# A change to a kernel

A Trainium2 kernel in raw Bass. Each change is traced through the code before it is run; then its result is given, and at the end why.

## The inputs

The reference program's inputs, by name, type and shape:

~~~text
L0_attn_x: float32 [32, 256, 128]
L0_attn_Wq: float32 [128, 128]
L0_attn_bq: float32 [128]
L0_attn_Wk: float32 [128, 128]
L0_attn_bk: float32 [128]
L0_attn_Wv: float32 [128, 128]
L0_attn_bv: float32 [128]
L0_attn_Wo: float32 [128, 128]
L0_attn_bo: float32 [128]
L0_attn_prior_lambda: float32 []
L0_ffn_gate_w: float32 [12, 128]
L0_ffn_expert_bias: float32 [12]
L0_ffn_w1: float32 [8, 256, 128]
L0_ffn_w2: float32 [8, 128, 256]
~~~

## The kernel

This version passes the check below. Parts that the changes do not touch are left out, as marked.

~~~python
from contextlib import ExitStack
import concourse.bass as bass
from concourse import mybir
F32 = mybir.dt.float32
F32R = mybir.dt.float32r
BF16 = mybir.dt.bfloat16
I32 = mybir.dt.int32
ALU = mybir.AluOpType
ACT = mybir.ActivationFunctionType
AX = mybir.AxisListType
P = 128
def wait(eng, sem, value):
    if not (isinstance(value, int) and value <= 0):
        eng.wait_ge(sem, value)
def alone(eng, waits_met):
    eng.sem_inc(waits_met, 1)
# ... lines 17 to 21 left out
def build(nc, x, wq, bq, wk, bk, wv, bv, wo, bo, lam, gate, ebias, w1, w2, ident, tri, prior, out, reach):
    N, D = x.shape
    E = gate.shape[1]
    FE = w1.shape[1] // 256
    L = prior.shape[0]
# ... lines 27 to 34 left out
    SEG = ((0, 8), (8, 8), (16, 16), (32, 16), (48, 16), (0, 16), (16, 16), (32, 16), (48, 8), (56, 8))
    NSEG = len(SEG)
    HALF = 5
    TS = max(n for _, n in SEG)
    GS = 256
    groups = [(2 * n * P + FE * (GS - 1)) // GS for _, n in SEG]
# ... lines 41 to 50 left out
        total = [0]
        for c in counts:
            total.append(total[-1] + c)
        return total
    G0 = through(groups)
# ... lines 56 to 61 stand in the diff
    def added(b, step, q, t0, t1, each=1):
        for i, t in enumerate(range(t0, t1)):
            ADDS.setdefault((b, step + i // each), []).append((q, t))
    added(-1, 2, 0, 4, 8)
    for j in range(4):
# ... lines 67 to 69 left out
    for b, t0, t1 in ((13, 0, 2), (14, 2, 6), (15, 6, 10), (16, 10, 14), (17, 14, 16)):
        added(b, 0, 3, t0, t1)
    for b, t0, t1 in ((18, 0, 4), (19, 4, 6), (20, 6, 8), (21, 8, 10), (22, 10, 12), (23, 12, 14), (24, 14, 16)):
        added(b, 0, 4, t0, t1)
    for b, t0, t1 in ((24, 0, 2), (25, 2, 6), (26, 6, 10), (27, 10, 14), (28, 14, 16)):
        added(b, 2 if b == 24 else 0, 5, t0, t1)
    added(29, 4, 6, 0, 8, 2)
    added(30, 4, 6, 8, 16, 2)
    def plan(nxt):
        if not nxt:
            return {}
        nk = SEG[nxt][1] // 4
        f = 7 + nk if nk == 4 else 8
        at = {"stats": (0, 1, 2, 3)[:nk], "moments": (1, 3)[:nk // 2], "norm": (3, 4, 6, 7)[:nk],
# ... lines 84 to 89 stand in the diff
                plans.setdefault(g, []).append((what, i))
        return plans
    def landed(q):
        return sum(32 * SEG[i][1] for i in range(q % 2, q + 1, 2))
    assert D == P and FE * 256 == w1.shape[1] and KT == 2 and G * J == H and E == 12 and FE == 8
    sizes = sorted(set(groups))
    xg_all = {(n, i): nc.dram_tensor(f"xg{n}_{i}", (n * GS, 2 * D), BF16).ap() for n in sizes for i in range(2)}
    yg_all = {(n, i): nc.dram_tensor(f"yg{n}_{i}", (n * GS + 16, D), F32).ap() for n in sizes for i in range(2)}
# ... lines 98 to 100 left out
    with ExitStack() as ctx:
        def sb(name, shape, dt=F32):
            return ctx.enter_context(nc.sbuf_tensor(name, shape, dt))
        def sem(name):
            return ctx.enter_context(nc.semaphore(name))
        x_all = sb("x_all", [P, TILES * D])
        big = sb("big", [P, 2 * TS * D])
        w1_f = big[:, 0:FE * 256].rearrange("p (e f) -> p e f", f=256)
        w2_f = big[:, FE * 256:].rearrange("p (e f) -> p e f", f=2 * D)
        y_back = big[:].rearrange("p (t c d) -> p t c d", c=2, d=D)
# ... lines 111 to 114 left out
        ident_f = sb("ident_f", [P, P])
# ... lines 116 to 119 left out
        zeros = sb("zeros", [P, 2 * D], BF16)
# ... lines 121 to 123 left out
        stats = sb("stats", [P, TS, 6])
        meanvar = sb("meanvar", [P, TS, 2])
        var_eps = sb("var_eps", [P, TS])
        rstd = sb("rstd", [P, TS])
        xn = sb("xn", [P, TS, D])
        xs = sb("xs", [P, 2, TS, 2 * D], BF16)
# ... lines 130 to 146 left out
        w_zero = sb("w_zero", [P, TS])
        z_gain = sb("z_gain", [P, TS])
        z_scale = sb("z_scale", [P, 2, TS])
        z_bias = sb("z_bias", [P, 2, TS])
# ... lines 151 to 183 left out
        bv_b = sb("bv_b", [P, D])
        bo_b = sb("bo_b", [P, D])
# ... lines 186 to 194 left out
        a_xn = sb("a_xn", [P, KT, D])
# ... lines 196 to 207 left out
        o_n = sb("o_n", [P, KT, D])
        o_hi = sb("o_hi", [P, L], BF16)
        o_lo = sb("o_lo", [P, L], BF16)
        bo_parts = sb("bo_parts", [P, D], BF16)
        three_rows = sb("three_rows", [P, P], BF16)
        banks = ctx.enter_context(nc.psum_tensor("banks", [P, 8, 512], F32))
        x_in = [sem(f"x_in{s}") for s in range(HALF)]
        consts_in, w1_in, w2_in, gate_in, attn_in = (
            sem("consts_in"), sem("w1_in"), sem("w2_in"), sem("gate_in"), sem("attn_in"))
        zero_in = {k: sem(f"zero_in{k[0]}_{k[1]}") for k in xg_all}
        out_stored = sem("out_stored")
        pool_set, dve_set, pool_split, ffn_ready, tri_ready, attn_ready, attn_pool_ready = (
# ... lines 220 to 226 stand in the diff
            "owners_ready slots_ready zero_ready zero_added").split()}
        C = {n: sem(f"c_{n}") for n in (
            "up_done hi_ready lo_ready down_done y_ready").split()}
        scattered = [sem(f"scattered{i}") for i in range(2)]
        cols_in = [sem(f"cols_in{i}") for i in range(RX)]
        y_out = [sem(f"y_out{i}") for i in range(RY)]
        gathered = [sem(f"gathered{t}") for t in range(TS)]
        kq_in = [sem(f"kq_in{i}") for i in range(2)]
        kq_out = sem("kq_out")
        combined = sem("combined")
        A = {n: sem(f"a_{n}") for n in (
# ... lines 238 to 242 left out
        def tile_cols(t, n=1):
            return x_all[:, bass.ds(t * D, n * D)]
        block = ctx.enter_context(nc.Block())
        @block.sync
        def _(sp):
            x_tiles = x.rearrange("(n p) d -> p n d", p=P)
            xv = x_all[:].rearrange("p (n d) -> p n d", d=D)
            def load_x(q):
                t0, nt = SEG[q]
                sp.dma_start(xv[:, t0:t0 + nt, :], x_tiles[:, t0:t0 + nt, :]).then_inc(x_in[q], 16)
            load_x(0)
            sp.dma_start(ident_f[:], ident).then_inc(consts_in, 16)
# ... lines 255 to 271 left out
            sp.dma_start(bv_b[:], bv.broadcast_to([P, D])).then_inc(attn_in, 16)
            sp.dma_start(bo_b[:], bo.broadcast_to([P, D])).then_inc(attn_in, 16)
# ... lines 274 to 280 left out
            def load_cols(q, g):
                n = G0[q] + g
                if g == 0:
                    sp.wait_ge(scattered[q % 2], landed(q))
                wait(sp, C["up_done"], n + 1 - RX)
                sp.dma_start_transpose(x_cols[:, n % RX], xg[q][g * GS:(g + 1) * GS, :]).then_inc(cols_in[n % RX], 16)
            def store_y(q, g):
# ... lines 288 to 292 left out
                rows = yg[q][g * GS:(g + 1) * GS, :]
                sp.dma_start(rows.rearrange("(p j) d -> p (j d)", p=P),
                             y_rows[:, n % RY].rearrange("p j d -> p (j d)")).then_inc(y_out[n % RY], 16)
            def store_out(q):
                t0, nt = SEG[q]
                sp.wait_ge(combined, T0[q + 1])
                sp.dma_start(out_tiles[:, t0:t0 + nt, :], xv[:, t0:t0 + nt, :]).then_inc(out_stored, 16)
# ... lines 300 to 309 left out
            def keep_rows(b):
# ... lines 311 to 313 left out
                for part, rows in enumerate((kq_hi, kq_lo)):
                    sp.dma_start(kq_kept[:, 2 * part:2 * part + 2, :], rows[:]).then_inc(kq_out, 16)
# ... lines 316 to 347 left out
            sp.wait_ge(out_stored, 16 * (NSEG - HALF))
        U, Y, GR, TF = (0, 1), (2, 3), 4, 7
        ST, MX, PV, M = (0, 1), (2, 3, 4), 5, (6, 7)
        RK = 256
        @block.tensor
        def _(pe):
            def turn_tokens(q, k):
                m = K0[q] + k
# ... lines 356 to 362 stand in the diff
                wait(pe, R["xtf_ready"], m + 1)
                if k == 0:
                    wait(pe, R["ranks_read"], q)
                for t in range(4):
                    mm = pe.matmul(banks[:, GR, bass.ts(4 * k + t, E)], xt_f[:, k % 2, bass.ts(t, P)], gate_t[:],
                                   start=True, stop=True)
                mm.then_inc(R["gate_done"], 1)
            def count_ranks(q):
                nt = SEG[q][1]
# ... lines 372 to 374 left out
                pe.matmul(banks[:, GR, RK:RK + nt * E], tri_h[:], chosen[:, 0:nt * E], start=True, stop=False,
                          skip_group_check=True)
                for k in range(1, nt + 1):
                    mm = pe.matmul(banks[:, GR, RK + k * E:RK + (nt + 1) * E], ones_h[:],
                                   chosen[:, 0:(nt + 1 - k) * E], start=False, stop=k == nt, skip_group_check=True)
                mm.then_inc(R["ranked_done"], 1)
            def route(q):
                nk = SEG[q][1] // 4
                for k in range(nk):
                    turn_tokens(q, k)
                    if k >= 1:
                        gate_logits(q, k - 1)
                gate_logits(q, nk - 1)
                count_ranks(q)
# ... lines 389 to 393 left out
            def up(q, g, e):
                n = G0[q] + g
                pe.wait_ge(cols_in[n % RX], 16 * (n // RX + 1))
                wait(pe, C["hi_ready"], n - 1)
                hi, lo = x_cols[:, n % RX, 0, :], x_cols[:, n % RX, 1, :]
                for c in range(2):
                    o = banks[:, U[n % 2], bass.ts(c, GS)]
                    w_hi = w_all[:, bass.ds(e + c * P, P)]
                    w_lo = w_all[:, bass.ds(e + 256 + c * P, P)]
                    pe.matmul(o, w_hi, hi, start=True, stop=False)
                    pe.matmul(o, w_hi, lo, start=False, stop=False)
                    mm = pe.matmul(o, w_lo, hi, start=False, stop=True)
                mm.then_inc(C["up_done"], 1)
            def down(q, g, e):
# ... lines 408 to 410 left out
                for c in range(2):
                    w_hi = w_all[:, bass.ds(e + 512 + c * P, P)]
                    w_lo = w_all[:, bass.ds(e + 768 + c * P, P)]
                    for j in range(2):
# ... lines 415 to 419 left out
                        mm = pe.matmul(o, h_lo[:, n % 4, cols], w_hi, start=False, stop=c == 1, skip_group_check=True)
                mm.then_inc(C["down_done"], 1)
            def experts(q, nxt=None, b=None):
                ng = groups[q]
                at = plan(nxt)
# ... lines 425 to 452 left out
            def banks_back(q, nxt=None):
                pe.wait_ge(C["hi_ready"], G0[q + 1])
                pe.wait_ge(C["y_ready"], G0[q + 1])
                if nxt:
                    pe.wait_ge(R["xtf_ready"], K0[nxt + 1])
                    pe.wait_ge(R["ranks_read"], nxt + 1)
            pe.wait_ge(consts_in, 32)
            pe.wait_ge(gate_in, 32)
            def turn_tokens_of(b):
# ... lines 462 to 464 left out
                for t in range(KT):
                    mm = pe.transpose(banks[:, M[0], bass.ts(t, P)], a_xn[:, t, :], ident_f[:])
                mm.then_inc(A["xn_turned"], 1)
            def project(b):
                wait(pe, A["xt_ready"], b + 1)
                for which, w_hi, w_lo in ((0, wq_hi, wq_lo), (1, wk_hi, wk_lo)):
# ... lines 471 to 473 left out
                    mm = pe.matmul(o, w_lo[:], a_xt_hi[:], start=False, stop=True)
                mm.then_inc(A["kq_done"], 1)
# ... lines 476 to 508 left out
            def prior_to_scores(b, u0):
                for u in (u0, u0 + 1):
                    for r in range(4):
                        mm = add_band(ST[u % 2], u % 8 // 4, r)
                    mm.then_inc(A["st_done"], 1)
            def prior_to_raws(rb, v0):
                for v in (v0, v0 + 1):
                    for r in range(4):
                        mm = add_band(MX[(16 * rb + v) % 3], v % 8 // 4, r)
                    mm.then_inc(A["raw_done"], 1)
            def weighted(b, par, w):
# ... lines 520 to 526 left out
                for j in range(J):
                    mm = pe.matmul(banks[32 * j:32 * j + 32, PV, bass.ts(k, L)],
# ... lines 529 to 531 left out
                mm.then_inc(A["pv_done"], 1)
            def turn_cols(b, par, gp):
                wait(pe, A["cols_ready"], 2 * b + gp + 1)
                o = banks[:, M[1], :].bitcast(BF16)
                for k in range(2):
                    for qt in range(KT):
                        mm = pe.transpose(o[:, bass.ts(2 * k + qt, P)],
                                          max_cols[:, gp, k, qt].rearrange("p j c -> p (j c)"), ident_h[:])
                mm.then_inc(A["cols_turned"], 1)
            def turn(b, par, ahead=True, main=True, behind=True):
                nxt = 1 - par
                for s in range(8):
# ... lines 544 to 553 left out
                    if s == 1:
                        if behind:
                            weighted(b - 1, nxt, 7)
                        if ahead:
                            wait(pe, A["xt_ready"], b + 2)
                            wait(pe, A["shift_ready"], 2 * b + 1)
                            for t in range(KT):
# ... lines 561 to 563 left out
                                mm = pe.matmul(o, a_xt_lo[:, bass.ts(t, P)], wv_hi[:], start=False, stop=True)
                            mm.then_inc(A["v_done"], 1)
# ... lines 566 to 577 left out
                    if s == 4:
                        if main:
                            weighted(b, par, 2)
                        if behind:
# ... lines 582 to 584 left out
                            for qt in range(KT):
# ... lines 586 to 588 left out
                                for g in range(G):
                                    mm = pe.transpose(banks[:, M[1 - qt], bass.ts(g, P)],
                                                      ot_sb[:, g, bass.ts(qt, P)], ident_f[:])
                                mm.then_inc(A["ot_turned"], 1)
                    if s == 5:
                        if main:
                            weighted(b, par, 3)
                        if behind:
                            wait(pe, A["o_ready"], b)
                            for t in range(KT):
                                mm = pe.transpose(banks[:, M[1], bass.ts(t, P)], o_n[:, 1 - t, :], ident_f[:])
                            mm.then_inc(A["on_turned"], 1)
                    if s == 6:
                        if main:
                            weighted(b, par, 4)
                        if behind:
                            wait(pe, A["o_ready2"], b)
                            for t in range(KT):
# ... lines 607 to 610 left out
                                mm = pe.matmul(o, o_lo[:, bass.ts(t, P)], wo_hi[:], start=False, stop=True)
                            mm.then_inc(A["proj_done"], 1)
# ... lines 613 to 630 left out
            for b in range(1, NBATCH - 1):
                if b in PHASES:
                    q, nxt = PHASES[b]
# ... lines 634 to 642 left out
        def _(act):
            def token_cols(q, k):
# ... lines 645 to 647 left out
                act.activation(xt_f[:, k % 2, :], banks[:, TF, :], ACT.Copy).then_inc(R["xtf_ready"], 1)
# ... lines 649 to 653 left out
            def route(q):
                for k in range(SEG[q][1] // 4):
                    token_cols(q, k)
                weigh(q)
# ... lines 658 to 664 left out
            def silu(q, g):
# ... lines 666 to 671 left out
                act.activation(by_parity(h_hi[:, n % 4, :]), u, ACT.Silu).then_inc(C["hi_ready"], 1)
# ... lines 673 to 678 left out
            def experts(q, nxt=None, zero=()):
                ng = groups[q]
                at = plan(nxt)
# ... lines 682 to 705 left out
            def token_cols_of(b):
                wait(act, A["xn_turned"], b + 1)
                wait(act, A["v_done"], b)
                act.activation(a_xt_hi[:], banks[:, M[0], 0:L], ACT.Copy).then_inc(A["xt_hi_ready"], 1)
# ... lines 710 to 716 left out
            def turn(b, par, ahead=True, main=True, behind=True, zero=0):
                for s in range(8):
                    if s == 2 and behind:
                        wait(act, A["pv_done"], 8 * b)
                        wait(act, A["ot_turned"], 2 * b - 2)
                        act.activation(ot_sb[:, 2:4, :].rearrange("p g c -> p (g c)"),
                                       banks[:, PV, :], ACT.Copy).then_inc(A["ot_ready"], 1)
                    if s == 6 and main:
                        wait(act, A["pv_done"], 8 * b + 4)
                        wait(act, A["ot_turned"], 2 * b)
                        act.activation(ot_sb[:, 0:2, :].rearrange("p g c -> p (g c)"),
                                       banks[:, PV, :], ACT.Copy).then_inc(A["ot_ready"], 1)
                    for u in (2 * s, 2 * s + 1):
                        if main:
# ... lines 731 to 733 left out
                            act.activation(probs[:, q % 2, u % 4, :], banks[:, ST[u % 2], :],
                                           ACT.Exp).then_inc(A["exp_done"], 1)
                    if zero:
                        for c in range(SEG[zero][1] // 8):
                            add_zero_expert(zero, s * (SEG[zero][1] // 8) + c)
# ... lines 739 to 742 left out
                    if s == 5 and behind:
                        wait(act, A["on_turned"], b)
                        wait(act, A["proj_done"], b - 1)
                        act.activation(o_hi[:], banks[:, M[1], 0:L], ACT.Copy).then_inc(A["o_hi_ready"], 1)
# ... lines 747 to 757 left out
            route(9)
# ... lines 759 to 761 left out
        def _(pool):
# ... lines 763 to 768 left out
            pool.iota(first_slot[:], pattern=[[GS, NG]], base=0, channel_multiplier=0,
                      allow_small_or_imprecise_dtypes=True)
            pool.iota(rank[:], pattern=[[-1, E]], base=E, channel_multiplier=0,
                      allow_small_or_imprecise_dtypes=True).then_inc(pool_set, 1)
            pool.memset(neg_half[:], -0.5)
# ... lines 774 to 780 stand in the diff
                pool.tensor_tensor(rstd[:, half], var_eps[:, half], neg_half[:, half],
                                   ALU.pow).then_inc(R["rstd_done"], 1)
            def token_roots(q):
                for h in range(SEG[q][1] // 8):
                    token_root(q, h)
# ... lines 786 to 788 left out
            def scatter_rows(q, t0, t1, paced=None):
                if t0 == 0:
                    pool.wait_ge(R["split_done"], K0[q + 1])
                    pool.wait_ge(R["slots_ready"], q + 1)
                    pool.wait_ge(zero_in[groups[q], q % 2], 32)
                    if q >= 2:
                        pool.wait_ge(C["up_done"], G0[q - 1])
                for t in range(t0, t1):
                    for c in range(2):
                        pace(paced, c)
                        pool.indirect_dma_start(
                            xg[q], bass.IndirectOffsetOnAxis(slots[:, q % 4, c, t:t + 1], 0),
                            xs[:, q % 2, t, :], None, bounds_check=groups[q] * GS - 1,
                            oob_is_err=False).then_inc(scattered[q % 2], 16)
            def gather_rows(q, t0, t1, paced=None):
                if t0 == 0:
# ... lines 805 to 807 left out
                for t in range(t0, t1):
                    for c in range(2):
                        pace(paced, c)
                        i = (T0[q] + t) % TS
                        pool.indirect_dma_start(
                            y_back[:, i, c, :], None, yg[q],
                            bass.IndirectOffsetOnAxis(slots[:, q % 4, c, t:t + 1], 0)).then_inc(gathered[i], 16)
            def attention_constants():
                n = [0]
                def done(ins):
                    n[0] += 1
                    ins.then_inc(pool_split, 1)
                    pool.wait_ge(pool_split, n[0])
                def split(hi, lo, src):
                    done(pool.tensor_copy(hi, src))
                    return pool.tensor_tensor(lo, src, hi, ALU.subtract)
                pool.memset(max_cols[:], 0.0)
                done(pool.memset(v_op[:], 0.0))
                pool.memset(v_op[:, :, :, :, HD:HD + 1], 1.0)
                pool.wait_ge(attn_in, 192)
                pool.wait_ge(dve_set, 1)
                split(wq_hi[:], wq_lo[:], wq_s[:])
                split(wk_hi[:], wk_lo[:], wstage[:, 1, :])
                split(wv_hi[:], wv_lo[:], wstage[:, 2, :])
                split(wo_hi[:], wo_lo[:], wstage[:, 3, :]).then_inc(attn_pool_ready, 1)
            def root(S, b, n, ve, rs, mv):
                wait(pool, S["var_ready"], b + 1)
                alone(pool, waits_met)
                pool.tensor_scalar(ve[:], mv[:, :, 1], EPS, 1.0, ALU.add, ALU.mult).then_inc(S["rstd_step"], 1)
# ... lines 837 to 839 left out
            def norm_apply(S, b, tile0, n, mv, rs, dst):
                wait(pool, S["var_ready"], b + 1)
                wait(pool, S["xn_turned"], b)
                pool.tensor_tensor(dst[:], tile_cols(tile0, n).rearrange("p (t d) -> p t d", d=D),
                                   bc(mv[:, :, 0], 2, D), ALU.subtract).then_inc(S["norm_step"], 1)
                wait(pool, S["norm_step"], b + 1)
                wait(pool, S["rstd_ready"], b + 1)
                pool.tensor_tensor(dst[:], dst[:], bc(rs[:], 2, D), ALU.mult).then_inc(S["xn_ready"], 1)
            def batch_norm(b):
                root(A, b, KT, a_var_eps, a_rstd, a_meanvar)
                norm_apply(A, b, KT * b, KT, a_meanvar, a_rstd, a_xn)
            def spread(rows, q, t0, t1, b, steps, first=0):
                n = 2 * (t1 - t0)
                normed = b + (first > 5)
                for t in range(t0, t1):
                    at = [first + (2 * (t - t0) + c) * steps // n for c in range(2)]
                    if normed * 8 + 6 <= b * 8 + at[0] and normed + 3 < NBATCH:
                        batch_norm(normed + 3)
                        normed += 1
                    same = at[0] == at[1]
                    counts = [16 * b + 2 * at[0] + (1 if same else 2), 16 * b + 2 * at[1] + 2]
                    rows(q, t, t + 1, (A["st_done"], *counts))
                if normed * 8 + 6 <= b * 8 + first + steps and normed + 3 < NBATCH:
                    batch_norm(normed + 3)
            def beside_block(rows, q, t0, t1, block, done="y_ready", root=None, over=None):
                n = 2 * (t1 - t0)
                g0, ng = over or (1, groups[block])
                halves = list(range(SEG[root][1] // 8)) if root else []
                for i, t in enumerate(range(t0, t1)):
                    after = [g0 + (2 * i + c) * ng // n for c in range(2)]
                    while halves and after[1] > 2 * halves[0]:
                        token_root(root, halves.pop(0))
                    rows(q, t, t + 1, (C[done], G0[block] + after[0], G0[block] + after[1]))
            def norm_turns(b0, b1):
# ... lines 874 to 883 stand in the diff
            batch_norm(0)
            beside_block(gather_rows, 0, 4, 8, 1, over=(9, 4))
            batch_norm(1)
            beside_block(scatter_rows, 2, 2, 5, 1, over=(12, 4))
            scatter_rows(2, 5, 7)
            scatter_rows(2, 7, 8, (A["raw_done"], 4, 6))
            scatter_rows(2, 8, 9, (A["raw_done"], 8, 10))
            batch_norm(2)
            for b in range(4):
                spread(gather_rows, 1, 2 * b, 2 * b + 2, b, 4)
                spread(scatter_rows, 2, 9 + 2 * b, min(11 + 2 * b, 16), b, 4, 4)
            beside_block(scatter_rows, 3, 0, 5, 2, root=4)
            for b in range(4, 10):
                spread(gather_rows, 2, 2 * b - 8, 2 * b - 6, b, 4)
                spread(scatter_rows, 3, 2 * b - 3, min(2 * b - 1, 16), b, 4, 4)
            beside_block(scatter_rows, 4, 0, 10, 3, root=5)
            for b in range(10, 12):
                spread(gather_rows, 2, 2 * b - 8, 2 * b - 6, b, 4)
                spread(scatter_rows, 4, 2 * b - 10, 2 * b - 8, b, 4, 4)
            spread(gather_rows, 3, 0, 2, 12, 4)
            spread(scatter_rows, 4, 14, 16, 12, 4, 4)
            spread(gather_rows, 3, 2, 6, 13, 8)
            beside_block(scatter_rows, 5, 0, 12, 4)
            spread(gather_rows, 3, 6, 14, 14, 16)
            spread(gather_rows, 3, 14, 16, 16, 4)
            spread(scatter_rows, 5, 12, 14, 16, 4, 4)
            spread(scatter_rows, 5, 14, 16, 17, 4)
            norm_turns(17, 18)
            beside_block(gather_rows, 4, 0, 10, 5, root=6)
            for b in range(18, 21):
                spread(gather_rows, 4, 2 * b - 26, 2 * b - 24, b, 4)
                spread(scatter_rows, 6, 2 * b - 36, 2 * b - 34, b, 4, 4)
            spread(scatter_rows, 6, 6, 14, 21, 16)
            spread(scatter_rows, 6, 14, 16, 23, 4)
# ... lines 918 to 920 left out
            beside_block(gather_rows, 5, 4, 16, 6, root=7)
            spread(scatter_rows, 7, 0, 16, 25, 28)
            norm_turns(28, 29)
            beside_block(gather_rows, 6, 0, 16, 7, root=8)
            spread(scatter_rows, 8, 0, 8, 29, 8)
            spread(gather_rows, 7, 0, 12, 30, 16)
            token_roots(9)
            pool.wait_ge(R["gate_done"], K0[NSEG])
            gather_rows(7, 12, 16)
            beside_block(scatter_rows, 9, 0, 8, 8, "hi_ready")
            gather_rows(8, 0, 2)
            beside_block(gather_rows, 8, 2, 8, 9, "hi_ready", over=(1, 14))
            gather_rows(9, 0, 8)
        @block.vector
        def _(dve):
            def norm_stats(S, b, tile0, n, st, mv):
                q = next(i for i in range(HALF) if SEG[i][0] + SEG[i][1] > tile0)
                dve.wait_ge(combined, T0[q] + tile0 + n - SEG[q][0])
                wait(dve, S["stats_done"], b)
                for t in range(n):
                    i = dve.bn_stats(st[:, t, :], tile_cols(tile0 + t))
# ... lines 942 to 944 left out
                alone(dve, waits_met)
# ... lines 946 to 949 left out
            def link(ins):
                steps[0] += 1
                ins.then_inc(R["step"], 1)
                dve.wait_ge(R["step"], steps[0])
            def token_stats(q, k):
                t0 = SEG[q][0]
                if k == 0 and q < HALF:
                    dve.wait_ge(x_in[q], 16)
# ... lines 958 to 987 stand in the diff
                link(dve.tensor_tensor(logits[:, 0:nt], banks[:, GR, 0:nt * E].rearrange("p (t e) -> p t e", e=E),
                                       bc(ebias_b[:], 1, nt), ALU.add))
                link(dve.tensor_reduce(top0[:, 0:nt], logits[:, 0:nt], AX.X, ALU.max))
                link(dve.tensor_tensor(eq[:, 0:nt], logits[:, 0:nt], bc(top0[:, 0:nt], 2, E), ALU.is_equal))
                link(dve.tensor_tensor(ranked[:, 0:nt], eq[:, 0:nt], bc(rank[:], 1, nt), ALU.mult))
                link(dve.tensor_reduce(first0[:, 0:nt], ranked[:, 0:nt], AX.X, ALU.max))
                link(dve.tensor_tensor(hot0[:, 0:nt], bc(rank[:], 1, nt), bc(first0[:, 0:nt], 2, E), ALU.is_equal))
            def second_choice(q):
                nt = SEG[q][1]
                link(dve.scalar_tensor_tensor(masked[:, 0:nt], hot0[:, 0:nt], LOWEST, logits[:, 0:nt], ALU.mult, ALU.add))
                link(dve.tensor_reduce(top1[:, 0:nt], masked[:, 0:nt], AX.X, ALU.max))
                wait(dve, R["tanh_ready"], q)
                dve.tensor_tensor(gap[:, 0:nt], top0[:, 0:nt], top1[:, 0:nt], ALU.subtract).then_inc(R["gap_ready"], 1)
                link(dve.tensor_tensor(eq[:, 0:nt], masked[:, 0:nt], bc(top1[:, 0:nt], 2, E), ALU.is_equal))
                link(dve.tensor_tensor(ranked[:, 0:nt], eq[:, 0:nt], bc(rank[:], 1, nt), ALU.mult))
                link(dve.tensor_reduce(first1[:, 0:nt], ranked[:, 0:nt], AX.X, ALU.max))
                link(dve.tensor_tensor(hot1[:, 0:nt], bc(rank[:], 1, nt), bc(first1[:, 0:nt], 2, E), ALU.is_equal))
# ... lines 1005 to 1007 left out
            def weights(q):
                nt = SEG[q][1]
                dve.wait_ge(R["tanh_ready"], q + 1)
                dve.tensor_scalar(wts[:, q % 4, 0, 0:nt], tanh_gap[:, 0:nt], 0.25, 0.25, ALU.mult, ALU.add)
                dve.tensor_scalar(wts[:, q % 4, 1, 0:nt], tanh_gap[:, 0:nt], -0.25, 0.25, ALU.mult,
                                  ALU.add).then_inc(R["weights_ready"], 1)
                dve.wait_ge(R["weights_ready"], q + 1)
                dve.scalar_tensor_tensor(z0[:, 0:nt], first0[:, 0:nt], float(E - FE), wts[:, q % 4, 0, 0:nt], ALU.is_le, ALU.mult)
                link(dve.scalar_tensor_tensor(z1[:, 0:nt], first1[:, 0:nt], float(E - FE), wts[:, q % 4, 1, 0:nt],
# ... lines 1017 to 1025 stand in the diff
                dve.wait_ge(R["ranked_done"], q + 1)
                counts = banks[:, GR, RK + nt * E:RK + nt * E + FE]
                link(dve.tensor_scalar(n_shift[:], counts, 1.0 / GS, (GS - 1.0) / GS - 0.5 + 0.5 / GS,
                                       ALU.mult, ALU.add))
                link(dve.tensor_scalar(n_round[:], n_shift[:], MAGIC, None, ALU.add))
                link(dve.tensor_scalar(scan0[:, 4:], n_round[:], -MAGIC, float(GS), ALU.add, ALU.mult))
                link(dve.tensor_tensor(scan1[:, 4:], scan0[:, 4:], scan0[:, 3:3 + FE], ALU.add))
                link(dve.tensor_tensor(scan2[:, 4:], scan1[:, 4:], scan1[:, 2:2 + FE], ALU.add))
                link(dve.tensor_tensor(ends[:], scan2[:, 4:], scan2[:, 0:FE], ALU.add))
                dve.tensor_tensor(past[:], bc(first_slot[0:1, :], 2, FE), bc(ends[0:1, :], 1, NG), ALU.is_ge)
                link(dve.tensor_tensor(base[:, 0:FE], ends[:], scan0[:, 4:], ALU.subtract))
            def token_slots(q):
                link(dve.tensor_reduce(owner_f[:], past[:], AX.X, ALU.add))
                dve.tensor_scalar(owner[:, q % 4, 0:NG], owner_f[:], FE - 1.0, float(WE), ALU.min,
                                  ALU.mult).then_inc(R["owners_ready"], 1)
                nt = SEG[q][1]
                dve.tensor_tensor(slot_e[:, 0:nt], banks[:, GR, RK:RK + nt * E].rearrange("p (t e) -> p t e", e=E),
                                  bc(base[:], 1, nt), ALU.add).then_inc(R["ranks_read"], 1)
                dve.wait_ge(R["ranks_read"], q + 1)
                dve.tensor_tensor(pick0[:, 0:nt], slot_e[:, 0:nt], hot0[:, 0:nt], ALU.mult)
                link(dve.tensor_tensor(pick1[:, 0:nt], slot_e[:, 0:nt], hot1[:, 0:nt], ALU.mult))
                dve.tensor_reduce(slot0[:, 0:nt], pick0[:, 0:nt], AX.X, ALU.add)
                link(dve.tensor_reduce(slot1[:, 0:nt], pick1[:, 0:nt], AX.X, ALU.add))
# ... lines 1049 to 1062 stand in the diff
                expert_bases(q)
                token_slots(q)
            def combine(q, t):
                n = T0[q] + t
                dve.wait_ge(gathered[n % TS], 32 * (n // TS + 1))
                dve.wait_ge(R["zero_added"], T0[q + 1])
                xt = tile_cols(SEG[q][0] + t)
                link(dve.scalar_tensor_tensor(xt, y_back[:, n % TS, 0, :], wts[:, q % 4, 0, t:t + 1], xt,
                                              ALU.mult, ALU.add))
                dve.scalar_tensor_tensor(xt, y_back[:, n % TS, 1, :], wts[:, q % 4, 1, t:t + 1], xt,
                                         ALU.mult, ALU.add).then_inc(combined, 1)
            def low_part(q, g):
                n = G0[q] + g
                dve.wait_ge(C["hi_ready"], n + 1)
                wait(dve, C["down_done"], n - 3)
                dve.tensor_tensor(h_lo[:, n % 4, :], h_f[:, n % 3, :], h_hi[:, n % 4, :],
                                  ALU.subtract).then_inc(C["lo_ready"], 1)
            def experts(q, nxt=None):
                ng = groups[q]
                at = plan(nxt)
                for g in range(max(ng, *at, 0) + 1):
                    if g < ng:
                        low_part(q, g)
                    for what, i in at.get(g, ()):
                        if what == "stats":
                            token_stats(nxt, i)
                        if what == "moments":
                            token_moments(nxt, i)
                        if what == "norm":
                            token_norm(nxt, i)
                        if what == "first":
                            first_choice(nxt)
                        if what == "second":
                            second_choice(nxt)
                        if what == "weights":
                            weights(nxt)
                        if what == "bases":
# ... lines 1100 to 1105 stand in the diff
                        batch_stats(0)
                    if q == 1 and g == 12:
                        combine(0, 2)
                        combine(0, 3)
                        batch_stats(1)
# ... lines 1111 to 1118 left out
                n[0] += 1
                ins.then_inc(dve_set, 1)
                dve.wait_ge(dve_set, n[0])
            wv4 = w_all[:].rearrange("p (e c) -> p e c", c=WE)
            def low_weights():
# ... lines 1124 to 1138 stand in the diff
                done(dve.tensor_copy(bo_parts[:], bo_b[:]))
                for r in range(0, 96, 32):
                    dve.memset(three_rows[r:r + 1, :], 1.0)
                done(dve.tensor_tensor(bo_b[:], bo_b[:], bo_parts[:], ALU.subtract))
# ... lines 1143 to 1148 stand in the diff
                dve.tensor_copy(band_parts[32:64, :], band[32:64, :])
                done(dve.tensor_copy(band_parts[64:96, :], band[64:96, :]))
                dve.tensor_tensor(band_parts[64:96, :], band[64:96, :], band_parts[64:96, :],
                                  ALU.subtract).then_inc(attn_ready, 1)
            dve.wait_ge(consts_in, 32)
            dve.wait_ge(gate_in, 32)
# ... lines 1155 to 1165 stand in the diff
                gp, qt, j = v // 8, v % 8 // 4, v % 4
                wait(dve, A["raw_done"], 16 * b + v + 1)
                if v % 8 == 0:
                    wait(dve, A["cols_ready"], 2 * b + gp - 1)
                dve.tensor_reduce(row_max[:, gp, :, qt, j], banks[:, MX[(16 * b + v) % 3], :].rearrange("p (k c) -> p k c", k=2),
                                  AX.X, ALU.max).then_inc(A["max_done"], 1)
            def columns(b, gp):
# ... lines 1173 to 1177 left out
                dve.tensor_scalar(hi, rm, -1.0, None, ALU.mult).then_inc(A["max_step"], 1)
                wait(dve, A["max_step"], 2 * b + gp + 1)
                dve.scalar_tensor_tensor(lo, rm, -1.0, hi, ALU.mult, ALU.subtract).then_inc(A["cols_ready"], 1)
            def merge(b, par, gp):
# ... lines 1182 to 1184 left out
                two = slice(2 * gp, 2 * gp + 2)
                dve.tensor_tensor(q_op[:, two, :].rearrange("p g c -> p (g c)"),
                                  banks[:, M[1], :].bitcast(BF16)[:, 0:2 * L],
                                  q_in[:, par, two, :].rearrange("p g c -> p (g c)"), ALU.add).then_inc(A["shift_ready"], 1)
            def token_low(b):
                wait(dve, A["xt_hi_ready"], b + 1)
                dve.tensor_tensor(a_xt_lo[:], banks[:, M[0], 0:L], a_xt_hi[:], ALU.subtract).then_inc(A["xt_ready"], 1)
            def low_part_of(b):
                wait(dve, A["kq_hi_ready"], b + 1)
                for which in range(2):
                    i = dve.scalar_tensor_tensor(kq_lo[:, which, :], banks[:, M[0], bass.ts(which, L)],
                                                 bias_col[:, which:which + 1], kq_hi[:, which, :], ALU.add, ALU.subtract)
                i.then_inc(A["kq_ready"], 1)
            def turn(b, par, ahead=True, main=True, behind=True):
                nxt = 1 - par
                for s in range(8):
                    rb, v = (b, 2 * s + 10) if s < 3 else (b + 1, 2 * s - 6)
                    raws = main if s < 3 else ahead
                    if s == 6 and behind:
                        wait(dve, A["o_hi_ready"], b)
                        wait(dve, A["proj_done"], b - 1)
                        dve.tensor_tensor(o_lo[:], banks[:, M[1], 0:L], o_hi[:],
                                          ALU.subtract).then_inc(A["o_ready2"], 1)
# ... lines 1208 to 1220 left out
                    if s == 1 and ahead:
                        wait(dve, A["v_done"], b + 2)
                        dve.tensor_tensor(v_op[:, nxt, :, :, 0:HD],
                                          banks[:, M[1], 0:KT * D].rearrange("p (t h d) -> p t h d", t=KT, d=HD),
                                          bc(bv_b[:].rearrange("p (h d) -> p h d", d=HD), 1, KT),
                                          ALU.add).then_inc(A["v_ready"], 1)
                    if s == 4 and behind:
                        wait(dve, A["ot_turned"], 2 * b)
                        wait(dve, A["on_turned"], b - 1)
                        ov = banks[:, M[0]:M[1] + 1, :].rearrange("p q (h c) -> p q h c", c=32)
                        dve.reciprocal(rden[:], ov[:, :, :, HD]).then_inc(A["rden_step"], 1)
                        wait(dve, A["rden_step"], b)
                        dve.tensor_tensor(o_n[:].rearrange("p q (h d) -> p q h d", d=HD), ov[:, :, :, 0:HD],
                                          bc(rden[:], 3, HD), ALU.mult).then_inc(A["o_ready"], 1)
# ... lines 1235 to 1238 left out
                    if s == 7 and behind:
                        wait(dve, A["proj_done"], b)
                        wait(dve, A["x_added"], b - 1)
                        xt = tile_cols(KT * (b - 1), KT)
                        dve.tensor_tensor(xt, banks[:, M[0], 0:KT * D], xt,
# ... lines 1244 to 1247 left out
            turn(-1, 1, main=False, behind=False)
            turn(0, 0, behind=False)
            for b in range(1, NBATCH - 1):
                if b in PHASES:
                    experts(*PHASES[b])
# ... lines 1253 to 1259 stand in the diff
                combine(7, t)
            for t in range(SEG[8][1]):
                combine(8, t)
            for t in range(SEG[9][1]):
                combine(9, t)
def kernel(**inputs):
# ... lines 1266 to 1271 left out
    B, L, D = x.shape
# ... lines 1273 to 1279 left out
    arrays = {
        "x": x.reshape(B * L, D),
        "wq": f32("L0_attn_Wq").T, "bq": f32("L0_attn_bq").reshape(1, D),
        "wk": f32("L0_attn_Wk").T, "bk": f32("L0_attn_bk").reshape(1, D),
        "wv": f32("L0_attn_Wv").T, "bv": f32("L0_attn_bv").reshape(1, D),
        "wo": f32("L0_attn_Wo").T, "bo": f32("L0_attn_bo").reshape(1, D),
# ... lines 1286 to 1288 left out
        "w1": w1.transpose(2, 0, 1).reshape(D, FE * F),
        "w2": w2.transpose(0, 2, 1).reshape(FE * F // 128, 128, D).transpose(1, 0, 2).reshape(128, -1),
# ... lines 1291 to 1303 left out
~~~

## The check

Each version is built for the chip and then run in the instruction-level simulator with its race detector on. The run must end, and the outputs must be finite and agree with the reference within bounds. A version can fail by a data race, a semaphore race, a deadlock, NaN or inf, wrong values, a read of memory that it has not written, or a refusal by the build. The simulator fills memory that was never written with NaN and refuses most reads of bytes that still belong to an earlier tile.

## Change 1, to the kernel above

~~~diff
--- before.py
+++ after.py
@@ -56,6 +56,7 @@
     T0 = through(n for _, n in SEG)
     K0 = through(n // 4 for _, n in SEG)
     H0 = through(n // 8 for _, n in SEG)
+    OFF = [8 if q == 1 else 0 for q in range(NSEG)]
     PHASES = {4: (2, 4), 10: (3, 5), 14: (4, None), 18: (5, 6), 25: (6, 7), 29: (7, 8)}
     ZERO = {-1: 2, 0: 3, 4: 4, 10: 5, 18: 6, 25: 7, 29: 8}
     ADDS = {}
@@ -84,6 +85,8 @@
               "turn": (5, 6, 8, 9)[:nk], "gate": (6, 7, 9, 10)[:nk],
               "first": (f,), "second": (f + 1,), "ranks": (f + 3,), "weigh": (f + 3,), "weights": (f + 3,),
               "bases": (f + 4,), "slots": (f + 5,)}
+        if nxt == 2:
+            at.update({"stats": (), "moments": ()})
         plans = {}
         for what, groups_at in at.items():
             for i, g in enumerate(groups_at):
@@ -220,7 +223,7 @@
             sem("pool_set"), sem("dve_set"), sem("pool_split"), sem("ffn_ready"), sem("tri_ready"), sem("attn_ready"),
             sem("attn_pool_ready"))
         high_ready = sem("high_ready")
-        waits_met = sem("waits_met")
+        waits_met, issued = sem("waits_met"), sem("issued")
         R = {n: sem(f"r_{n}") for n in (
             "stats_done aggr_done eps_added rstd_done xn_ready xn_turned xtf_ready gate_done hi_done split_done "
             "step gap_ready tanh_ready weights_ready chosen_ready ranked_done ranks_read "
@@ -356,7 +359,7 @@
                 wait(pe, R["xn_ready"], m + 1)
                 wait(pe, R["xtf_ready"], m)
                 for t in range(4):
-                    mm = pe.transpose(banks[:, TF, bass.ts(t, P)], xn[:, 4 * k + t, :], ident_f[:])
+                    mm = pe.transpose(banks[:, TF, bass.ts(t, P)], xn[:, OFF[q] + 4 * k + t, :], ident_f[:])
                 mm.then_inc(R["xn_turned"], 1)
             def gate_logits(q, k):
                 m = K0[q] + k
@@ -774,7 +777,7 @@
             pool.memset(q_in[:], 0.0).then_inc(pool_set, 1)
             def token_root(q, h):
                 pool.wait_ge(R["aggr_done"], H0[q] + h + 1)
-                half = slice(8 * h, 8 * h + 8)
+                half = slice(OFF[q] + 8 * h, OFF[q] + 8 * h + 8)
                 pool.tensor_scalar(var_eps[:, half], meanvar[:, half, 1], EPS, 1.0, ALU.add,
                                    ALU.mult).then_inc(R["eps_added"], 1)
                 pool.wait_ge(R["eps_added"], H0[q] + h + 1)
@@ -874,10 +877,12 @@
                 for b in range(b0, b1):
                     batch_norm(b + 3)
             token_roots(0)
-            scatter_rows(0, 0, 2)
             token_roots(1)
-            scatter_rows(0, 2, 8)
-            beside_block(scatter_rows, 1, 0, 8, 0, "hi_ready", root=2)
+            scatter_rows(0, 0, 7)
+            alone(pool, issued)
+            scatter_rows(0, 7, 8)
+            token_roots(2)
+            beside_block(scatter_rows, 1, 0, 8, 0, "hi_ready")
             attention_constants()
             beside_block(scatter_rows, 2, 0, 2, 1, root=3, over=(1, 4))
             beside_block(gather_rows, 0, 0, 4, 1, over=(4, 5))
@@ -958,30 +963,35 @@
                 if k == 0 and q >= HALF:
                     dve.wait_ge(A["x_added"], (t0 + SEG[q][1]) // KT)
                 for t in range(4 * k, 4 * k + 4):
-                    i = dve.bn_stats(stats[:, t, :], tile_cols(t0 + t))
+                    i = dve.bn_stats(stats[:, OFF[q] + t, :], tile_cols(t0 + t))
                 i.then_inc(R["stats_done"], 1)
             def token_moments(q, h):
                 dve.wait_ge(R["stats_done"], K0[q] + 2 * h + 2)
                 wait(dve, R["xn_ready"], K0[q])
-                for t in range(8 * h, 8 * h + 8):
+                for t in range(OFF[q] + 8 * h, OFF[q] + 8 * h + 8):
                     i = dve.bn_aggr(meanvar[:, t, :], stats[:, t, :])
                 i.then_inc(R["aggr_done"], 1)
-            def token_norm(q, k):
-                m = K0[q] + k
+            def token_rows(q, k):
                 dve.wait_ge(R["rstd_done"], H0[q] + k // 2 + 1)
                 wait(dve, R["xn_turned"], K0[q])
                 for t in range(4 * k, 4 * k + 4):
-                    i = dve.tensor_scalar(xn[:, t, :], tile_cols(SEG[q][0] + t), meanvar[:, t, 0:1],
-                                          rstd[:, t:t + 1], ALU.subtract, ALU.mult)
+                    o = OFF[q] + t
+                    i = dve.tensor_scalar(xn[:, o, :], tile_cols(SEG[q][0] + t), meanvar[:, o, 0:1],
+                                          rstd[:, o:o + 1], ALU.subtract, ALU.mult)
                 i.then_inc(R["xn_ready"], 1)
+            def token_split(q, k):
+                m = K0[q] + k
                 if q >= 2:
                     dve.wait_ge(scattered[q % 2], landed(q - 2))
                 dve.wait_ge(R["xn_ready"], m + 1)
-                four = slice(4 * k, 4 * k + 4)
-                dve.tensor_copy(xs[:, q % 2, four, 0:D], xn[:, four, :]).then_inc(R["hi_done"], 1)
+                four, rows = slice(4 * k, 4 * k + 4), slice(OFF[q] + 4 * k, OFF[q] + 4 * k + 4)
+                dve.tensor_copy(xs[:, q % 2, four, 0:D], xn[:, rows, :]).then_inc(R["hi_done"], 1)
                 dve.wait_ge(R["hi_done"], m + 1)
-                dve.tensor_tensor(xs[:, q % 2, four, D:2 * D], xn[:, four, :], xs[:, q % 2, four, 0:D],
+                dve.tensor_tensor(xs[:, q % 2, four, D:2 * D], xn[:, rows, :], xs[:, q % 2, four, 0:D],
                                   ALU.subtract).then_inc(R["split_done"], 1)
+            def token_norm(q, k):
+                token_rows(q, k)
+                token_split(q, k)
             def first_choice(q):
                 nt = SEG[q][1]
                 dve.wait_ge(R["gate_done"], K0[q + 1])
@@ -1017,9 +1027,9 @@
                                               ALU.is_le, ALU.mult))
                 link(dve.tensor_tensor(w_zero[:, 0:nt], z0[:, 0:nt], z1[:, 0:nt], ALU.add))
                 wait(dve, R["zero_added"], T0[max(q - 1, 0)])
-                link(dve.tensor_tensor(z_gain[:, 0:nt], w_zero[:, 0:nt], rstd[:, 0:nt], ALU.mult))
+                link(dve.tensor_tensor(z_gain[:, 0:nt], w_zero[:, 0:nt], rstd[:, OFF[q]:OFF[q] + nt], ALU.mult))
                 dve.tensor_scalar(z_scale[:, q % 2, 0:nt], z_gain[:, 0:nt], 1.0, None, ALU.add)
-                dve.scalar_tensor_tensor(z_bias[:, q % 2, 0:nt], z_gain[:, 0:nt], -1.0, meanvar[:, 0:nt, 0], ALU.mult,
+                dve.scalar_tensor_tensor(z_bias[:, q % 2, 0:nt], z_gain[:, 0:nt], -1.0, meanvar[:, OFF[q]:OFF[q] + nt, 0], ALU.mult,
                                          ALU.mult).then_inc(R["zero_ready"], 1)
             def expert_bases(q):
                 nt = SEG[q][1]
@@ -1049,14 +1059,17 @@
                 dve.tensor_scalar(slots[:, q % 4, 0, 0:nt], slot0[:, 0:nt], float(groups[q] * GS), None, ALU.min)
                 dve.tensor_scalar(slots[:, q % 4, 1, 0:nt], slot1[:, 0:nt], float(groups[q] * GS), None,
                                   ALU.min).then_inc(R["slots_ready"], 1)
-            def route(q):
-                nk = SEG[q][1] // 4
-                for k in range(nk):
+            def all_moments(q):
+                for k in range(SEG[q][1] // 4):
                     token_stats(q, k)
                     if k % 2 == 1:
                         token_moments(q, k // 2)
-                for k in range(nk):
-                    token_norm(q, k)
+            def all_norms(q):
+                for k in range(SEG[q][1] // 4):
+                    token_rows(q, k)
+                for k in range(SEG[q][1] // 4):
+                    token_split(q, k)
+            def choices(q):
                 first_choice(q)
                 second_choice(q)
                 weights(q)
@@ -1100,6 +1113,12 @@
                             expert_bases(nxt)
                         if what == "slots":
                             token_slots(nxt)
+                    if q == 0 and g == 0:
+                        key_constants()
+                    if q == 0 and g == 1:
+                        bias_constants()
+                    if q == 0 and g == 2:
+                        band_constants()
                     if q == 1 and g == 9:
                         combine(0, 0)
                         combine(0, 1)
@@ -1124,15 +1143,17 @@
                 dve.wait_ge(high_ready, 2)
                 dve.tensor_tensor(wv4[:, :, 256:512], w1_f, wv4[:, :, 0:256], ALU.subtract).then_inc(ffn_ready, 1)
                 dve.tensor_tensor(wv4[:, :, 768:1024], w2_f, wv4[:, :, 512:768], ALU.subtract).then_inc(ffn_ready, 1)
+            def attention_scale():
                 dve.wait_ge(attn_in, 192)
                 dve.tensor_scalar(wq_s[:], wstage[:, 0, :], QSCALE, None, ALU.mult).then_inc(dve_set, 1)
                 n[0] += 1
-            def attention_constants():
+            def key_constants():
                 dve.tensor_scalar(bias_col[:, 0:1], bias_col[:, 0:1], QSCALE, None, ALU.mult)
                 iv = ident_f[:].rearrange("p (j c) -> p j c", c=32)
                 done(dve.tensor_reduce(k_rows[:, 0:1], iv[:, :, 3:8:4], AX.XY, ALU.add))
                 dve.tensor_copy(k_op[:].rearrange("p b g c -> p (b g c)"),
                                 k_rows[:, 0:1].broadcast_to([P, 2 * G * L]))
+            def bias_constants():
                 done(dve.tensor_reduce(thirds_f[:], ident_f[0:96, :].rearrange("p (j c) -> p c j", c=32), AX.X, ALU.add))
                 dve.tensor_copy(thirds[:], thirds_f[:])
                 dve.memset(three_rows[:], 0.0)
@@ -1143,6 +1164,7 @@
                 dve.tensor_copy(bo_parts[32:33, :], bo_b[32:33, :])
                 done(dve.tensor_copy(bo_parts[64:65, :], bo_b[64:65, :]))
                 dve.tensor_tensor(bo_parts[64:65, :], bo_b[64:65, :], bo_parts[64:65, :], ALU.subtract)
+            def band_constants():
                 done(dve.tensor_scalar(band[:], band[:], lam_b[0:96, 0:1], None, ALU.mult))
                 done(dve.tensor_copy(band_parts[:], band[:]))
                 done(dve.tensor_tensor(band[:], band[:], band_parts[:], ALU.subtract))
@@ -1155,11 +1177,17 @@
             dve.wait_ge(pool_set, 2)
             dve.tensor_copy(ident_h[:], ident_f[:])
             dve.tensor_copy(tri_h[:], tri_f[:]).then_inc(tri_ready, 1)
-            route(0)
-            route(1)
+            all_moments(0)
+            all_norms(0)
+            all_moments(1)
+            choices(0)
+            all_norms(1)
+            choices(1)
+            attention_scale()
+            all_moments(2)
+            dve.wait_ge(issued, 1)
             low_weights()
             experts(0, 2)
-            attention_constants()
             def batch_stats(b):
                 norm_stats(A, b, KT * b, KT, a_stats, a_meanvar)
             def maxima(b, v):
@@ -1253,7 +1281,9 @@
                 turn(b, b % 2)
             turn(NBATCH - 1, 1, ahead=False)
             turn(NBATCH, 0, ahead=False, main=False)
-            route(9)
+            all_moments(9)
+            all_norms(9)
+            choices(9)
             experts(8)
             experts(9)
             for t in range(12, 16):
~~~

### Trace

1. Hunks in order.
- `OFF`: 8 for q = 1, else 0.
- `plan`: for nxt = 2, "stats" and "moments" become empty.
- New semaphore `issued`.
- PE `turn_tokens`: reads `xn` at `OFF[q] + 4 * k + t` into bank TF.
- Pool `token_root`: `half` shifted by `OFF[q]`.
- Pool start: `token_roots(1)` moves before all of segment 0's scatters; `alone(pool, issued)` after seven tiles; `token_roots(2)` before the paced scatter of segment 1, which drops `root=2`.
- DVE: `stats`, `meanvar`, `xn`, `rstd` indices shifted; `token_norm` split into `token_rows` and `token_split`.
- `weights`: `rstd` and `meanvar` shifted.
- `route` becomes `all_moments`, `all_norms`, `choices`.
- `experts`: constants at q = 0, g = 0, 1, 2.
- `low_weights` and `attention_constants` are cut into pieces; the start and the `route(9)` call are rewritten.

2. Shapes and indices. `SEG` starts with 8, 8, 16 tiles, so `K0` = 0, 2, 4, 8; `H0` = 0, 1, 2, 4; `T0` = 0, 8, 16; TS = 16. For q = 1, `token_stats` writes rows 8..11 (k=0) and 12..15 (k=1). `token_moments(1, 0)` runs t from 8 to 15, reading `stats[:, t]`. `token_root(1, 0)` uses slice(8, 16). `token_rows` writes `xn` 8..15 while its token tile stays `SEG[q][0] + t`. PE reads `xn` 8..15. `weights(1)` reads `rstd[:, 8:16]`. `xs` is unshifted for both `token_split` and `scatter_rows`, so these agree. All stay within 16.

3. Does anything overwrite segment 0's statistics before `weights(0)`? The DVE order is moments 0, norms 0, moments 1, choices 0, norms 1, choices 1. Moments 1 writes only rows 8..15, and Pool's root 1 writes `rstd` 8..15. So `choices(0)` still reads rows 0..7 of segment 0.

4. Does `all_moments(2)` overwrite live rows?
- `stats` 8..15 were last read by `bn_aggr` of segment 1. That raised `aggr_done` to 2, Pool's root waited on it, and DVE waited for `rstd_done` 2 in `token_rows(1, k)`, earlier in its queue.
- `meanvar`: `wait(dve, R["xn_ready"], K0[q])` asks for 4, which is every row write of segments 0 and 1. Pool's reads of `meanvar` precede `rstd_done` 2. The `z_bias` read of `weights(1)` is on the DVE itself, followed by linked steps of `expert_bases` that wait on later completions.
- `rstd`: Pool's `token_root(2, 0)` waits `aggr_done` 3 and `token_root(2, 1)` waits 4, both raised after `choices(1)`, so the `z_gain` reads come first.

5. `xn` reuse. `token_rows(1)` writes rows 8..15 after `xn_turned` 2; segment 0's copy sits in 0..7 anyway. `token_rows(2, 0)` at g = 3 waits `xn_turned` 4, so PE has read both segments. The `token_split` reads of segment 1 precede it on DVE and end with `split_done`, with the linked chain of `choices(1)` between.

6. Read-after-write inside the split pair. The rows of k = 0, 1 raise `xn_ready` to 1, 2; then `token_split` waits `xn_ready` m + 1, copies, waits `hi_done` m + 1, and subtracts. The Trainium skill warns that DVE's drain does not make a same-engine read after write safe; these semaphore waits supply that. All increments come from DVE in order, so the counts have one source.

7. Is there a cycle at the start?
- Pool: root 0 needs `aggr_done` 1, root 1 needs 2. DVE reaches 2 after `all_norms(0)`, which needs only `rstd_done` 1 and, for q = 0, no `scattered` wait.
- `choices(0)` needs `gate_done` 2 from PE, which needs `xn_ready` 2. `gate_logits(1, 0)` waits `ranks_read` 1, raised in `choices(0)`, which DVE issues before `all_norms(1)`.
- Pool's `scatter_rows(0, 0, 7)` needs `split_done` 2, `slots_ready` 1 and `zero_in`. None depends on the later `issued` wait by any printed line.
- DVE then waits `attn_in` 192, `x_in[2]` and `issued` 1. Pool increments `issued` after 14 DMAs without waiting on `low_weights`. SP's loads stand partly in left-out lines; the printed attention loads precede the definition of `load_cols` and carry no wait.

8. `experts(0, 2)`. `groups[0]` = (2048 + 2040) // 256 = 15, so g = 0, 1, 2 occur and each constant piece runs once. Norm of segment 2 at g = 3, 4, 6, 7 needs `rstd_done` 3 and 4. Pool runs `token_roots(2)` before any scatter paced on `hi_ready`, so Pool pacing cannot hold it. `token_split(2, 0)` waits `scattered[0]` ≥ `landed(0)` = 32 * 8 = 256, and Pool's 16 DMAs give 16 * 16 = 256. They were issued before `token_roots(2)`; t0 = 7 skips the opening waits, which t0 = 0 made already.

9. Constants. `attention_scale` waits `attn_in` 192 and raises `dve_set` to 1 with `n[0]` = 1, before any `done`. The first `done` in `key_constants` then waits 2, so the count agrees. Pool's `dve_set` 1 still means `wq_s` is written. Could constants now beside Pool's `attention_constants` collide? Pool writes `max_cols`, `v_op` and the weight halves; DVE writes `bias_col`, `k_rows`, `k_op`, `thirds_f`, `thirds`, `three_rows`, `bo_b`, `bo_parts`, `band` and `band_parts`: different names. `attn_ready` still sits on the last piece. The closures `key_constants` and the rest are defined before `experts(0, 2)` is called. In `experts`, `batch_stats` is still used only at q = 1.

10. Counters. `stats_done` goes 2, 4, then 8 for segment 2; `token_moments(2, 0)` waits 4 + 2 = 6 and h = 1 waits 8. `plan(2)` no longer emits those steps, so nothing is counted twice. `xs` and `z_scale` keep q % 2. `weights(2)` at g = 14 reads rows 0..15, all segment 2.

11. Zero-expert adds by ACT change `x` of segments 0 and 1. The early `all_moments(2)` reads tiles 16..31, loaded under `x_in[2]`, so it is disjoint. The `zero_ready` increments still follow the row reads of their own segment.

12. Segment 9: `all_moments(9)`, `all_norms(9)`, `choices(9)`, with OFF 0. Splits wait `scattered[1]` ≥ `landed(7)`; Pool issued segment 7's scatters earlier, before `token_roots(9)`. Only the order of rows and splits changes.

13. Resources. One semaphore is added; the printed ones plus the left-out `A` names sit well below 256, the count on the core, of which some are reserved. No buffer grows.

14. Weighing. The riskiest new access is the early overwrite of `meanvar` and `rstd` by segment 2; `wait(dve, R["xn_ready"], K0[q])`, the linked steps of `expert_bases` and `pool.wait_ge(R["aggr_done"], H0[q] + h + 1)` close it. No fault was found in the printed lines; the residue is in SP's unseen load order. A pass is expected.

Verdict before the run: it passes the check (chance of passing: 90 in 100).

### Result

The version passed the check. It also gave the right result on a Trainium2 chip.

## Why change 1 passed

A near version failed with a semaphore race:

~~~text
SemaphoreRace: DVE (I-33613) waits for semaphore $150 scattered0 >= 224, which can be met by Pool (I-30720) (incremented it to 16), Pool (I-30723) (incremented it to 32), Pool (I-30726) (incremented it to 48), Pool (I-30729) (incremented it to 64), Pool (I-30732) (incremented it to 80), Pool (I-30735) (incremented it to 96), Pool (I-30738) (incremented it to 112), Pool (I-30741) (incremented it to 128), Pool (I-30744) (incremented it to 144), Pool (I-30747) (incremented it to 160), Pool (I-30750) (incremented it to 176), Pool (I-30753) (incremented it to 192), Pool (I-30756) (incremented it to 208), Pool (I-30759) (incremented it to 224) and also by Pool (I-30726) (incremented it to 48), Poo [cut]
~~~

From that version to this one:

~~~diff
--- before.py
+++ after.py
@@ -224,5 +224,5 @@
             sem("attn_pool_ready"))
         high_ready = sem("high_ready")
-        waits_met = sem("waits_met")
+        waits_met, issued = sem("waits_met"), sem("issued")
         R = {n: sem(f"r_{n}") for n in (
             "stats_done aggr_done eps_added rstd_done xn_ready xn_turned xtf_ready gate_done hi_done split_done "
@@ -879,5 +879,7 @@
             token_roots(0)
             token_roots(1)
-            scatter_rows(0, 0, 8)
+            scatter_rows(0, 0, 7)
+            alone(pool, issued)
+            scatter_rows(0, 7, 8)
             token_roots(2)
             beside_block(scatter_rows, 1, 0, 8, 0, "hi_ready")
@@ -1184,5 +1186,5 @@
             attention_scale()
             all_moments(2)
-            dve.wait_ge(scattered[0], 16 * 14)
+            dve.wait_ge(issued, 1)
             low_weights()
             experts(0, 2)
~~~

The delicate place is the new hold on the DVE before `low_weights()`. While it waits, Pool may have segment 0's 16 indirect DMAs in flight: 8 tiles, two each, every one adding 16 to `scattered[0]`.

The near version waited there with `dve.wait_ge(scattered[0], 16 * 14)`. The message says `scattered0 >= 224` "can be met by" a run ending at Pool I-30759 "and also by" a list starting at I-30726. That list is cut, but likely it swaps the first two DMAs for the last two. 224 is a partial count of 256, so it does not identify which DMAs have landed. The DMA page of the Trainium skill warns likewise that DMAs in flight sharing a semaphore fill each other's count.

The passing version splits the scatter at seven tiles, puts `alone(pool, issued)` between the parts and waits with `dve.wait_ge(issued, 1)`. Only that printed line raises `issued`, once, so one increment can meet the wait. It shows that 14 DMAs were issued, not that they landed.

Landing matters when `xs[:, 0]` is rewritten. There `dve.wait_ge(scattered[q % 2], landed(q - 2))` asks for 256, the full count. Segment 2's scatters cannot add to it early: `scatter_rows(2, ...)` first waits for `split_done` 8, raised after those waits.

The trace in hindsight. Steps 4, 5 and 8 carry the pass. Step 4 orders the overwrite of `meanvar` and `rstd`, step 5 that of `xn`, and step 8 gets 256 from 16 DMAs of 16, the full count.

Step 7 treats `issued` only as a possible cycle. It does not ask whether one increment alone can meet the wait, which is where the near version broke.

The result settles the doubt in step 7 about left-out SP loads. Step 9's "used only at q = 1" and step 13's "well below 256" rested partly on left-out lines; the pass shows that the build accepted the semaphores.

To carry over. When a wait is added to pace one engine behind another engine's DMAs, check whether its value is a partial count of DMAs in flight on one semaphore; a separate single increment at the issue point marks issue only, so a compute engine's reuse of the buffer still needs proof that the DMAs are complete, which the full count gives here.
